# Re-sequencing the self-attention pipeline drain inside the first cross-attention slots on ScalarE and VectorE

A Trainium2 kernel in raw Bass, reviewed for correctness before it was run.

## The reference

~~~python
import numpy as np
import jax
import jax.numpy as jnp
def _softmax(x, axis=-1):
    return jax.nn.softmax(x, axis=axis)
def _gelu(x):
    return jax.nn.gelu(x, approximate=True)
def _silu(x):
    return jax.nn.silu(x)
def _sigmoid(x):
    return jax.nn.sigmoid(x)
def _layernorm(x, axis=-1, eps=1e-05):
    m = jnp.mean(x, axis=axis, keepdims=True)
    v = jnp.var(x, axis=axis, keepdims=True)
    return (x - m) / jnp.sqrt(v + eps)
def _scatter_add(tgt, idx, src, axis=0):
    return tgt.at[idx].add(src)
def _segment_sum(src, seg, n):
    return jax.ops.segment_sum(src, seg, n)
kernel_name = 'mk_decoder_preln_d1_seqx_r4_f8b758'
def setup_inputs(seed: int=0):
    np.random.seed(seed)
    _w = jnp.asarray
    def _rec_inputs():
        import jax
        import jax.numpy as jnp
        _rk = jax.random.key(seed)
        x = -0.0002928 + 1 * jax.random.normal(jax.random.fold_in(_rk, 1), (16, 128, 256), jnp.float32)
        _lenS = 128 - jax.random.randint(jax.random.fold_in(_rk, 7), (16,), 0, max(1, 128 // 4) + 1, jnp.int32)
        _lenS2 = 128 - jax.random.randint(jax.random.fold_in(_rk, 8), (16,), 0, max(1, 128 // 4) + 1, jnp.int32)
        _ctx_512P = jax.random.normal(jax.random.fold_in(_rk, 11), (16, 16, 128), jnp.float32)
        _ctx_512c = jax.random.dirichlet(jax.random.fold_in(_rk, 511), 0.3 * jnp.ones((16,), jnp.float32), (16, 128))
        _ctx_512t = jnp.einsum('bsk,bkd->bsd', _ctx_512c, _ctx_512P)
        _ctx_512t = _ctx_512t * jax.lax.rsqrt(jnp.mean(jnp.square(_ctx_512t)) + 1e-12) * 0.953939
        ctx_512 = -1.52775e-05 + 0.999936 * (_ctx_512t + 0.3 * jax.random.normal(jax.random.fold_in(_rk, 611), (16, 128, 128), jnp.float32))
        return (x, ctx_512)
    x, ctx_512 = _rec_inputs()
    def _L0_attn_setup():
        import jax, jax.numpy as jnp
        import numpy as np
        CLIP_VAL = 8
        FRACTION_BITS = 12
        SCALE = float(2 ** FRACTION_BITS)
        EPS = 1.0 / SCALE
        HEADS = 16
        DIM_HEAD = 64
        def make_fxp(x):
            c = CLIP_VAL - EPS
            x = jnp.clip(x, -c, c)
            return jnp.trunc(x * SCALE) / SCALE
        key = jax.random.key(seed)
        k1, k2, k3, k4 = jax.random.split(key, 4)
        B, N, D = (4, 512, 256)
        inner = HEADS * DIM_HEAD
        x = jax.random.normal(k1, (B, N, D), dtype=jnp.float32)
        w_qkv = jax.random.normal(k2, (3 * inner, D), dtype=jnp.float32) * D ** (-0.5)
        w_proj = jax.random.normal(k3, (D, inner), dtype=jnp.float32) * inner ** (-0.5)
        b_proj = jax.random.normal(k4, (D,), dtype=jnp.float32) * 0.01
        return {'x': x, 'w_qkv': w_qkv, 'w_proj': w_proj, 'b_proj': b_proj}
    _L0_attn_all = _L0_attn_setup()
    _L0_attn_in = {k: v for k, v in _L0_attn_all.items() if k in ('w_qkv', 'w_proj', 'b_proj')}
    del _L0_attn_all
    def _L0_xattn_setup():
        import jax, jax.numpy as jnp
        import numpy as np
        NUM_HEADS = 16
        HEAD_DIM = 64
        Q_DIM = 256
        KV_DIM = 128
        INNER = NUM_HEADS * HEAD_DIM
        key = jax.random.key(seed)
        ks = jax.random.split(key, 7)
        B, N, M = (32, 128, 512)
        q = jax.random.normal(ks[0], (B, N, Q_DIM), dtype=jnp.float32)
        kv = jax.random.normal(ks[1], (B, M, KV_DIM), dtype=jnp.float32)
        Wq = jax.random.normal(ks[2], (Q_DIM, INNER), dtype=jnp.float32) / np.sqrt(Q_DIM)
        Wk = jax.random.normal(ks[3], (KV_DIM, INNER), dtype=jnp.float32) / np.sqrt(KV_DIM)
        Wv = jax.random.normal(ks[4], (KV_DIM, INNER), dtype=jnp.float32) / np.sqrt(KV_DIM)
        Wo = jax.random.normal(ks[5], (INNER, Q_DIM), dtype=jnp.float32) / np.sqrt(INNER)
        bo = jax.random.normal(ks[6], (Q_DIM,), dtype=jnp.float32) * 0.01
        return {'q': q, 'kv': kv, 'Wq': Wq, 'Wk': Wk, 'Wv': Wv, 'Wo': Wo, 'bo': bo}
    _L0_xattn_all = _L0_xattn_setup()
    _L0_xattn_in = {k: v for k, v in _L0_xattn_all.items() if k in ('Wq', 'Wk', 'Wv', 'Wo', 'bo')}
    del _L0_xattn_all
    def _L0_ffn_setup():
        import jax, jax.numpy as jnp
        import numpy as np
        D_MODEL, D_FF, NUM_EXPERTS, RANK, TOP_K = (256, 1024, 8, 16, 2)
        B, S = (8, 512)
        def _expert_ffn(h, wi_w, wo_w, A, Bm):
            inter = jnp.einsum('bsd,fd->bsf', h, wi_w)
            lora = jnp.einsum('bsr,fr->bsf', jnp.einsum('bsd,rd->bsr', h, A), Bm)
            inter = jax.nn.relu(inter + lora)
            return jnp.einsum('bsf,df->bsd', inter, wo_w)
        key = jax.random.key(seed)
        ks = jax.random.split(key, 8)
        hidden_states = jax.random.normal(ks[0], (B, S, D_MODEL), dtype=jnp.float32)
        wi_w = jax.random.normal(ks[1], (D_FF, D_MODEL), dtype=jnp.float32) * (1.0 / np.sqrt(D_MODEL))
        wo_w = jax.random.normal(ks[2], (D_MODEL, D_FF), dtype=jnp.float32) * (1.0 / np.sqrt(D_FF))
        lora_As = jax.random.uniform(ks[3], (NUM_EXPERTS, RANK, D_MODEL), dtype=jnp.float32, minval=-1.0, maxval=1.0) / np.sqrt(D_MODEL)
        lora_Bs = jax.random.normal(ks[4], (NUM_EXPERTS, D_FF, RANK), dtype=jnp.float32) * 0.02
        top_k_indices = jnp.arange(TOP_K, dtype=jnp.int32)
        top_k_values = jax.random.uniform(ks[5], (TOP_K,), dtype=jnp.float32)
        return {'hidden_states': hidden_states, 'wi_w': wi_w, 'wo_w': wo_w, 'lora_As': lora_As, 'lora_Bs': lora_Bs, 'top_k_indices': top_k_indices, 'top_k_values': top_k_values}
    _L0_ffn_all = _L0_ffn_setup()
    _L0_ffn_in = {k: v for k, v in _L0_ffn_all.items() if k in ('wi_w', 'wo_w', 'lora_As', 'lora_Bs', 'top_k_indices', 'top_k_values')}
    del _L0_ffn_all
    return {'x': x, 'ctx_512': ctx_512, 'L0_attn_w_qkv': _L0_attn_in['w_qkv'], 'L0_attn_w_proj': _L0_attn_in['w_proj'], 'L0_attn_b_proj': _L0_attn_in['b_proj'], 'L0_xattn_Wq': _L0_xattn_in['Wq'], 'L0_xattn_Wk': _L0_xattn_in['Wk'], 'L0_xattn_Wv': _L0_xattn_in['Wv'], 'L0_xattn_Wo': _L0_xattn_in['Wo'], 'L0_xattn_bo': _L0_xattn_in['bo'], 'L0_ffn_wi_w': _L0_ffn_in['wi_w'], 'L0_ffn_wo_w': _L0_ffn_in['wo_w'], 'L0_ffn_lora_As': _L0_ffn_in['lora_As'], 'L0_ffn_lora_Bs': _L0_ffn_in['lora_Bs'], 'L0_ffn_top_k_indices': _L0_ffn_in['top_k_indices'], 'L0_ffn_top_k_values': _L0_ffn_in['top_k_values']}
def reference(x, ctx_512, L0_attn_w_qkv, L0_attn_w_proj, L0_attn_b_proj, L0_xattn_Wq, L0_xattn_Wk, L0_xattn_Wv, L0_xattn_Wo, L0_xattn_bo, L0_ffn_wi_w, L0_ffn_wo_w, L0_ffn_lora_As, L0_ffn_lora_Bs, L0_ffn_top_k_indices, L0_ffn_top_k_values):
    import jax
    import jax.numpy as jnp
    def _L0_attn_ref(x, w_qkv, w_proj, b_proj):
        import jax, jax.numpy as jnp
        import numpy as np
        CLIP_VAL = 8
        FRACTION_BITS = 12
        SCALE = float(2 ** FRACTION_BITS)
        EPS = 1.0 / SCALE
        HEADS = 16
        DIM_HEAD = 64
        def make_fxp(x):
            c = CLIP_VAL - EPS
            x = jnp.clip(x, -c, c)
            return jnp.trunc(x * SCALE) / SCALE
        B, N, D = x.shape
        h, d = (HEADS, DIM_HEAD)
        scale = d ** (-0.5)
        qkv = jnp.einsum('bnd,ed->bne', x, w_qkv)
        q, k, v = jnp.split(qkv, 3, axis=-1)
        tohd = lambda t: t.reshape(B, N, h, d).transpose(0, 2, 1, 3)
        q, k, v = (make_fxp(tohd(q)), make_fxp(tohd(k)), make_fxp(tohd(v)))
        dots = make_fxp(jnp.einsum('bhnd,bhmd->bhnm', q, k) * scale)
        attn = make_fxp(jax.nn.softmax(dots, axis=-1))
        attn = make_fxp(attn)
        out = make_fxp(jnp.einsum('bhnm,bhmd->bhnd', attn, v))
        out = out.transpose(0, 2, 1, 3).reshape(B, N, h * d)
        out = make_fxp(jnp.einsum('bne,de->bnd', out, w_proj) + b_proj)
        out = make_fxp(out)
        return out
    def _L0_xattn_ref(q, kv, Wq, Wk, Wv, Wo, bo):
        import jax, jax.numpy as jnp
        import numpy as np
        NUM_HEADS = 16
        HEAD_DIM = 64
        Q_DIM = 256
        KV_DIM = 128
        INNER = NUM_HEADS * HEAD_DIM
        B, N, _ = q.shape
        M = kv.shape[1]
        scale = HEAD_DIM ** (-0.5)
        qh = (q @ Wq).reshape(B, N, NUM_HEADS, HEAD_DIM).transpose(0, 2, 1, 3)
        kh = (kv @ Wk).reshape(B, M, NUM_HEADS, HEAD_DIM).transpose(0, 2, 1, 3)
        vh = (kv @ Wv).reshape(B, M, NUM_HEADS, HEAD_DIM).transpose(0, 2, 1, 3)
        scores = jnp.einsum('bhnd,bhmd->bhnm', qh, kh) * scale
        attn = jax.nn.softmax(scores, axis=-1)
        out = jnp.einsum('bhnm,bhmd->bhnd', attn, vh)
        out = out.transpose(0, 2, 1, 3).reshape(B, N, INNER)
        return out @ Wo + bo
    def _L0_ffn_ref(hidden_states, wi_w, wo_w, lora_As, lora_Bs, top_k_indices, top_k_values):
        import jax, jax.numpy as jnp
        import numpy as np
        D_MODEL, D_FF, NUM_EXPERTS, RANK, TOP_K = (256, 1024, 8, 16, 2)
        B, S = (8, 512)
        def _expert_ffn(h, wi_w, wo_w, A, Bm):
            inter = jnp.einsum('bsd,fd->bsf', h, wi_w)
            lora = jnp.einsum('bsr,fr->bsf', jnp.einsum('bsd,rd->bsr', h, A), Bm)
            inter = jax.nn.relu(inter + lora)
            return jnp.einsum('bsf,df->bsd', inter, wo_w)
        out = jnp.zeros_like(hidden_states)
        for k in range(top_k_values.shape[0]):
            A = jnp.take(lora_As, top_k_indices[k], axis=0)
            Bm = jnp.take(lora_Bs, top_k_indices[k], axis=0)
            out = out + top_k_values[k] * _expert_ffn(hidden_states, wi_w, wo_w, A, Bm)
        return out
    x = x + _L0_attn_ref(_layernorm(x, axis=-1), L0_attn_w_qkv, L0_attn_w_proj, L0_attn_b_proj)
    x = x + _L0_xattn_ref(_layernorm(x, axis=-1), ctx_512, L0_xattn_Wq, L0_xattn_Wk, L0_xattn_Wv, L0_xattn_Wo, L0_xattn_bo)
    x = x + _L0_ffn_ref(_layernorm(x, axis=-1), L0_ffn_wi_w, L0_ffn_wo_w, L0_ffn_lora_As, L0_ffn_lora_Bs, L0_ffn_top_k_indices, L0_ffn_top_k_values)
    return x
_drawn_inputs = setup_inputs
def setup_inputs(seed=0):
    import zlib
    import numpy as np
    out = dict(_drawn_inputs(seed))
    spreads = {}
    factors = {'L0_attn_b_proj': 7.223,
     'L0_xattn_bo': 6.913,
     'L0_ffn_lora_As': 2.825,
     'L0_ffn_lora_Bs': 2.81,
     'L0_ffn_top_k_values': 8.0}
    for name, (base, spread) in spreads.items():
        noise = np.random.default_rng([zlib.crc32(name.encode()), seed]).standard_normal(out[name].shape)
        drawn = base * np.exp(spread * noise) if base else spread * noise
        out[name] = jnp.asarray(drawn.astype(out[name].dtype))
    for name, factor in factors.items():
        out[name] = (out[name] * factor).astype(out[name].dtype)
    return out
~~~

## The kernel before

This version deadlocked:

~~~text
DeadlockException: Deadlock detected!
simulate(): machine quiescent with 14 timeline(s) still parked — deadlock:
  core 0 I-1941: parked on DeviceAcquire { device: Engine { engine: PE, component: WAIT_STAGE }, role: OTHER, parts: DeviceParts { mask: 65535, mode: 0 } }
  core 0 I-1941: parked on SemWait { wait: SyncWait { sync_type: semaphore, id: 121, ant_name: Some("b_q"), wait_mode: sem_ge_imm, wait_value: Some(1), wait_reg: None }, receive_overhead_ns: 29 }
  core 0 I-1942: parked on DeviceAcquire { device: Engine { engine: PE, component: WAIT_STAGE }, role: OTHER, parts: DeviceParts { mask: 65535, mode: 0 } }
  core 0 I-1943: parked on DeviceAcquire { device: Engine { engine: PE, component: WAIT_STAGE }, role: OTHER, parts: DeviceParts { mask: 65535, mode: 0 } }
  core 0 I-1946: parked on DeviceAcquire { device: Engine { engine: PE, component: WAIT_STAGE }, role: OTHER, parts: DeviceParts { mask: 65535, mode: 0 } }
  core 0 I-195: parked on SemWait { wait: SyncWait { sync_type: semaphore, id: 117, ant_name: Some("b_cT"), wait_mode: sem_ge_imm, wait_value: Some(2), wait_reg: None }, receive_overhead_ns: 0 }
  core 0 I-4274: parked on SemWait { wait: SyncWait { sync_type: semaphore, id: 184, ant_name: Some("a_oi"), wait_mode: sem_ge_imm, wait_value: Some(31), wait_reg: None }, receive_overhead_ns: 4 }
[cut]
~~~

Parts that the change does not touch are left out, as marked.

~~~python
import numpy as np
import concourse.bass as bass
from concourse import mybir
from concourse.alu_op_type import AluOpType as ALU
F32 = mybir.dt.float32
F32R = mybir.dt.float32r
BF16 = mybir.dt.bfloat16
I16 = mybir.dt.int16
I32 = mybir.dt.int32
ACT = mybir.ActivationFunctionType
AX = mybir.AxisListType.X
P = 128
B, NT, D = 16, 128, 256
H, DH = 16, 64
E = H * DH
F = 1024
CTX = 128
RANK = 16
GB = 4
G = B // GB
TOK = GB * NT
KD = D // P
NP = H // 2
NF = F // P
FIX = 4096.0
GROW = 1.0 + 2.0 ** -22
LOW = -(8.0 * FIX - 1.0)
EPS = 1e-5
# ... lines 29 to 40 left out
BLOCKS = block_index(8)
def build(nc, x, ctx, w_qkv, w_proj, b_proj, Wq, Wk, Wv, Wo, bo, wi_w, wo_w, lora_As, lora_Bs,
# ... lines 43 to 69 left out
    k_sb = sb("k_sb", [P, 2, TOK], F32)
    e_sb = sb("e_sb", [P, 8, NT], F32)
    p_int = sb("p_int", [P, 8, NT], I16)
    y_sb = sb("y_sb", [P, 2, TOK], F32)
    aT_sb = sb("aT_sb", [P, 8, NT], F32)
    oT_hi = sb("oT_hi", [P, TOK], F32R)
    oT_lo = sb("oT_lo", [P, TOK], F32R)
    sgn = sb("sgn", [P, 2, TOK], BF16)
    ri = sb("ri", [P, 2, TOK], I16)
    near0 = sb("near0", [P, 2, TOK], F32)
    si = sb("si", [P, 2, TOK], I16)
    oi = sb("oi", [P, TOK], I16)
    zi = sb("zi", [P, TOK], I16)
    ident = sb("ident", [P, P], F32)
    ident_b = sb("ident_b", [P, P], BF16)
# ... lines 85 to 89 left out
    mhalf = sb("mhalf", [P, GB], F32)
    sums = sb("sums", [P, 8], F32)
    rsum = sb("rsum", [P, 8], F32)
    rsc = sb("rsc", [P, 8], F32)
    mx = sb("mx", [P, 8], F32)
# ... lines 95 to 123 left out
    banks = [nc.alloc_psum_tensor(f"bank{i}", [P, 512], F32) for i in range(8)]
    y_ps = banks[0:2]
    proj_ps = banks[2:4]
    s_ps = banks[4:6]
    t_ps = banks[6]
    o_ps = banks[7]
    one_ps = banks[2]
# ... lines 131 to 134 left out
    def sem(name):
        names.append(name)
        return nc.alloc_semaphore(name)
# ... lines 138 to 156 left out
    a_blk, a_sgn, a_ri, a_fx = sem("a_blk"), sem("a_sgn"), sem("a_ri"), sem("a_fx")
    a_S, a_y, a_near, a_si, a_clip, a_e = (sem(n) for n in ("a_S", "a_y", "a_near", "a_si", "a_clip", "a_e"))
    a_rs, a_rsc, a_p, a_T, a_aT = (sem(n) for n in ("a_rs", "a_rsc", "a_p", "a_T", "a_aT"))
    a_av, a_onear, a_oi, a_ohi, a_olo, a_pj = (sem(n) for n in ("a_av", "a_onear", "a_oi", "a_ohi", "a_olo", "a_pj"))
    a_z, a_zn, a_zi, a_zf, a_x = (sem(n) for n in ("a_z", "a_zn", "a_zi", "a_zf", "a_x"))
    def wait(eng, s, value):
# ... lines 163 to 165 left out
    PREP = []
# ... lines 167 to 172 left out
    B_CHUNKS = [(Wq.rearrange("(t p) e -> p t e", p=P)[:, i, :], wq_hi[:, i, :], wq_lo[:, i, :]) for i in range(KD)]
# ... lines 174 to 176 left out
    C_PREP = [("up", t, kt) for t in (0, 4) for kt in range(KD)] + [("down", t, None) for t in range(0, NF, 2)]
    C_PREP += [("lb1", t, None) for t in (0, 4)] + [("lb2", t, None) for t in (0, 4)] + [("la", 0, None)]
    with nc.Block() as block:
# ... lines 180 to 218 left out
        def _(pool):
            nc.gpsimd.memset(ident[:, :], 0.0).then_inc(g_const, 1)
            nc.gpsimd.memset(mhalf[:, :], -0.5).then_inc(g_const, 1)
            nc.gpsimd.memset(growth[:, :], FIX * GROW).then_inc(g_const, 1)
            pool.wait_ge(g_const, 3)
            nc.gpsimd.affine_select(out=ident[:, :], in_=ident[:, :], compare_op=ALU.not_equal, fill=1.0,
# ... lines 225 to 231 left out
            def a_weights(n):
                wait(pool, a_rs, n + 1)
                nc.gpsimd.tensor_tensor(rsc[:, :], rsum[:, :], growth[:, :], ALU.mult).then_inc(a_rsc, 1)
                wait(pool, a_T, n)
                wait(pool, a_rsc, n + 1)
                nc.gpsimd.sem_inc(g_tick, 1)
                for t in range(8):
                    i = nc.gpsimd.tensor_scalar(p_int[:, t, :], e_sb[:, t, :], rsc[:, t:t + 1], -0.5,
                                                ALU.mult, ALU.add)
                i.then_inc(a_p, 1)
            def a_slot(g, s, first=False):
                if not (first and s == 0):
                    a_weights(NP * g + s - 1)
# ... lines 245 to 250 left out
            for s in range(NP):
                a_slot(0, s, first=True)
                if s == 1:
                    pool.wait_ge(ld_bhi, 16 * len(B_CHUNKS))
# ... lines 255 to 259 left out
            with pool.Fori(1, G) as g:
                for s in range(NP):
                    a_slot(g, s)
            a_weights(NP * G - 1)
            def b_weights(n):
# ... lines 265 to 267 left out
                for t in range(8):
                    i = nc.gpsimd.tensor_scalar(p_f[:, t, :], e_sb[:, t, :], rsum[:, t:t + 1], 0.0, ALU.mult, ALU.add)
                i.then_inc(b_p, 1)
            def b_slot(g, s, first=False):
# ... lines 272 to 292 left out
        def _(pe):
# ... lines 294 to 339 left out
            def a_transpose(n):
                wait(pe, a_p, n + 1)
                wait(pe, a_aT, n)
                for t in range(8):
                    last = pe.transpose(t_ps[:, t * 64:(t + 1) * 64].bitcast(BF16),
                                        p_int[:, t, :].bitcast(BF16), ident_b[:, :])
                last.then_inc(a_T, 1)
            def a_attend(n, p, v_count):
                wait(pe, a_aT, n + 1)
                wait(pe, a_fx, v_count)
                wait(pe, a_oi, n)
                for b in range(GB):
                    for hh in range(2):
                        h0 = (2 * p + hh) * DH
                        last = pe.matmul(o_ps[hh * DH:(hh + 1) * DH, b * P:(b + 1) * P], v_sb[:, b, h0:h0 + DH],
                                         aT_sb[:, GB * hh + b, :], start=True, stop=True)
                last.then_inc(a_av, 1)
            def project_out(n, p, ready, done, weights, y_free):
                wait(pe, ready, n + 1)
                if p == 0:
                    wait(pe, *y_free)
                for b in range(GB):
                    first = p == 0 and b % 2 == 0
                    last = split3(y_ps[b // 2][:, (b % 2) * D:(b % 2 + 1) * D],
                                  [t[:, b * P:(b + 1) * P] for t in (oT_hi, oT_lo)],
                                  [w[:, p, :] for w in weights], first, p == NP - 1, skip_group_check=True)
                last.then_inc(done, 1)
            def a_scores(n, s, blk):
                wait(pe, a_fx, blk)
                wait(pe, a_y, 2 * n)
                for b in range(GB):
                    for hh in range(2):
# ... lines 372 to 375 left out
                        if b == GB - 1:
                            last.then_inc(a_S, 1)
            def a_slot(g, s, first=False, drain=False):
                n = NP * g + s
                base = block_index(s)
                if s > 0 and not drain:
                    a_block(g, base, s * P, True)
                    a_block(g, base + 1, E + s * P, True)
                lag2 = not (first and s < 2) and not (drain and s >= 2)
                if lag2 and (s > 0 or drain):
                    a_transpose(n - 2)
                if not (first and s < 3):
                    p = (s - 3) % NP
                    project_out(n - 3, p, a_olo, a_pj, (wpT_hi, wpT_lo), (a_z, 2 * g))
                if s == 0 and not drain:
                    a_block(g, base, s * P, True)
                    if lag2:
                        a_transpose(n - 2)
                    a_block(g, base + 1, E + s * P, True)
                if lag2:
                    p = (s - 2) % NP
                    gg = g if s >= 2 else g - 1
# ... lines 398 to 407 left out
            for s in range(NP):
                a_slot(0, s, first=True)
            with pe.Fori(1, G) as g:
                for s in range(NP):
                    a_slot(g, s)
            pe.wait_ge(wb_lo, len(B_CHUNKS))
            def b_block(g, s, what, i=0):
# ... lines 415 to 441 left out
            def b_transpose(n):
                wait(pe, b_p, n + 1)
                if isinstance(n, int) and n == 0:
                    wait(pe, a_aT, NP * G)
                wait(pe, b_pT, n)
                for hh in range(2):
# ... lines 448 to 450 left out
            def b_attend(n, p, v_count):
                wait(pe, b_pT, n + 1)
                wait(pe, b_v, v_count)
                if isinstance(n, int) and n == 0:
                    wait(pe, a_oi, NP * G)
                wait(pe, b_olo, n)
                for b in range(GB):
                    for hh in range(2):
                        h0 = (2 * p + hh) * DH
                        last = pe.matmul(o_ps[hh * DH:(hh + 1) * DH, b * P:(b + 1) * P], v_sb[:, b, h0:h0 + DH],
                                         aT_sb[:, GB * hh + b, :], start=True, stop=True)
                last.then_inc(b_av, 1)
            def b_scores(g, n, s):
# ... lines 464 to 476 left out
            def b_slot(g, s, first=False, drain=False):
                n = NP * g + s
                lag2 = not (first and s < 2) and not (drain and s >= 2)
                if s == 0 and not drain:
                    wait(pe, ld_ctx, 16 * (g + 1))
# ... lines 482 to 485 left out
                def transposes():
                    if first and s < 2:
                        a_transpose(NP * G + s - 2)
                    if lag2:
                        if s == 0:
                            wait(pe, ln_lo, 2 * (G + g) + 2)
                        b_transpose(n - 2)
                def project():
                    if first and s < 3:
                        project_out(NP * G + s - 3, NP + s - 3, a_olo, a_pj, (wpT_hi, wpT_lo), None)
                    else:
                        project_out(n - 3, (s - 3) % NP, b_olo, b_pj, (wo_hi, wo_lo),
                                    (a_z, 2 * G) if first else (b_z, 2 * g))
                def attend():
                    if first and s < 2:
                        a_attend(NP * G + s - 2, NP + s - 2, BLOCKS * (G - 1) + block_index(3) + 4)
                    if lag2:
                        p = (s - 2) % NP
                        gg = g if s >= 2 else g - 1
# ... lines 505 to 559 left out
            def c_slot(g, s, first=False, drain=False):
# ... lines 561 to 576 left out
                if not (first and s < 2):
# ... lines 578 to 581 left out
                    for b in range(GB):
                        last = split3(y_ps[b // 2][:, (b % 2) * D:(b % 2 + 1) * D],
                                      [t[:, b * P:(b + 1) * P] for t in (oT_hi, oT_lo)],
                                      [w[:, p, :] for w in (wdT_hi, wdT_lo)], p == 0 and b % 2 == 0, p == NF - 1,
                                      skip_group_check=True)
                    last.then_inc(c_dn, 1)
                if s == 0 and not drain:
                    wait(pe, ln_lo, 2 * (2 * G + g) + 2)
                    for kt in range(KD):
                        last = split3(low_ps[:, :], [w[:, kt, :] for w in (laT_hi, laT_lo)],
                                      [t[:, kt, :] for t in (xnT_hi, xnT_lo)], kt == 0, kt == KD - 1)
                    last.then_inc(c_t, 1)
                    up()
                if s == NF - 1:
                    normed_T(2 * G + g + 1, lambda: wait(pe, c_tlo, g + 1))
            for s in range(NF):
                c_slot(0, s, first=True)
            with pe.Fori(1, G) as g:
                for s in range(NF):
                    c_slot(g, s)
            for s in range(2):
                c_slot(G, s, drain=True)
        @block.scalar
        def _(act):
            for n, (what, t, kt) in enumerate(PREP):
                act.wait_ge(w_T, n + 1)
                dst = wqkvT_hi[:, kt, t * P:t * P + 512] if what == "qkv" else wpT_hi[:, t:t + 2, :].rearrange("p a d -> p (a d)")
                nc.scalar.activation(dst, banks[n % 8][:, :], ACT.Copy,
                                     scale=FIX * GROW if what == "qkv" else 1.0).then_inc(w_hi, 1)
            def xnT_high(n):
                for kt in range(KD):
                    wait(act, ln_T, 2 * n + kt + 1)
                    nc.scalar.copy(xnT_hi[:, kt, :], proj_ps[kt][:, :]).then_inc(ln_hi, 1)
            def sign_of(g, m):
                wait(act, a_blk, BLOCKS * g + m + 1)
                wait(act, a_ri, BLOCKS * g + m - 1)
                nc.scalar.activation(sgn[:, m % 2, :], proj_ps[m % 2][:, :], ACT.Sign).then_inc(a_sgn, 1)
            def a_slot(g, s, first=False, drain=False):
                n = NP * g + s
                base = block_index(s)
                if not drain:
                    if s > 0:
                        sign_of(g, base)
                        sign_of(g, base + 1)
                lag2 = not (first and s < 2) and not (drain and s >= 2)
                if lag2:
                    wait(act, a_T, n - 1)
                    wait(act, a_av, n - 2)
                    nc.scalar.activation(aT_sb[:, :, :].rearrange("p a t -> p (a t)"), t_ps[:, :].bitcast(I16),
                                         ACT.Copy, scale=1.0 / FIX).then_inc(a_aT, 1)
                if not drain and s == 0:
                    sign_of(g, base)
                    sign_of(g, base + 1)
                if (not (first and s == 0)) and not (drain and s >= 1):
                    wait(act, a_p, n - 1)
                    wait(act, a_rs, n - 1)
                    for i in range(2):
                        wait(act, a_clip, 2 * n - 1 + i)
                        for j in range(4):
                            t = 4 * i + j
                            last = nc.scalar.activation(e_sb[:, t, :], si[:, i, j * P:(j + 1) * P], ACT.Exp,
                                                        scale=1.0 / FIX, accum_out=sums[:, t:t + 1])
                        last.then_inc(a_e, 1)
                if not drain:
                    if s < 4:
                        sign_of(g, base + 2)
                        sign_of(g, base + 3)
                if lag2:
                    wait(act, a_oi, n - 1)
                    wait(act, a_pj, n - 2)
                    nc.scalar.copy(oT_hi[:, :], oi[:, :]).then_inc(a_ohi, 1)
                if not drain:
                    if s == NP - 1:
                        xnT_high(g + 1)
                    for i in range(2):
                        wait(act, a_S, 2 * n + i + 1)
                        wait(act, a_si, 2 * n + i - 1)
                        nc.scalar.copy(y_sb[:, i, :], s_ps[i][:, :]).then_inc(a_y, 1)
            xnT_high(0)
            for s in range(NP):
                a_slot(0, s, first=True)
            with act.Fori(1, G) as g:
                for s in range(NP):
                    a_slot(g, s)
            def b_slot(g, s, first=False, drain=False):
                n = NP * g + s
                lag2 = not (first and s < 2) and not (drain and s >= 2)
                if not drain:
                    if s == 0:
                        wait(act, b_cT, g + 1)
                        nc.scalar.copy(cT_hi[:, :], one_ps[:, :]).then_inc(b_chi, 1)
                    if first and s == 0:
                        a_slot(G, s, drain=True)
                    wait(act, b_S, 2 * n - 2)
                    wait(act, b_blk, BLOCKS * g + block_index(s) + 1)
                    if first and s < 2:
                        wait(act, a_S, 2 * (NP * G + s) - 2)
                    nc.scalar.copy(q_sb[:, s % 2, :], one_ps[:, :]).then_inc(b_q, 1)
                if first and s == 1:
                    a_slot(G, s, drain=True)
                if (not (first and s == 0)) and not (drain and s >= 1):
                    if first and s == 1:
                        wait(act, a_p, NP * G)
                    wait(act, b_p, n - 1)
                    wait(act, b_rs, n - 1)
                    for hh in range(2):
                        wait(act, b_nm, 2 * n - 1 + hh)
                        for t in range(GB * hh, GB * hh + GB):
                            last = nc.scalar.activation(e_sb[:, t, :], s_ps[hh][:, (t % 4) * P:(t % 4 + 1) * P], ACT.Exp,
                                                        bias=neg_max[:, t:t + 1], scale=DH ** -0.5,
                                                        accum_out=sums[:, t:t + 1])
                    last.then_inc(b_e, 1)
                if lag2:
                    wait(act, b_av, n - 1)
                    if first and s == 2:
                        wait(act, a_pj, NP * G)
                    wait(act, b_pj, n - 2)
                    nc.scalar.copy(oT_hi[:, :], o_ps[:, :]).then_inc(b_ohi, 1)
                if s == NP - 1:
                    xnT_high(G + g + 1)
            for s in range(NP):
                b_slot(0, s, first=True)
            with act.Fori(1, G) as g:
                for s in range(NP):
                    b_slot(g, s)
            for s in range(2):
                b_slot(G, s, drain=True)
            act.wait_ge(b_x, 2 * G)
            for n, (what, t, kt) in enumerate(C_PREP):
                act.wait_ge(cw_T, n + 1)
                bank = banks[n % 8]
                if what == "up":
                    last = nc.scalar.copy(wiT_hi[:, kt, t * P:t * P + 512], bank[:, :])
                elif what == "down":
                    last = nc.scalar.copy(wdT_hi[:, t:t + 2, :].rearrange("p a d -> p (a d)"), bank[:, :])
                elif what in ("lb1", "lb2"):
                    last = nc.scalar.copy((lb1T if what == "lb1" else lb2T)[:, t * P:t * P + 512], bank[0:96, :])
                else:
                    for j in range(4):
                        last = nc.scalar.copy(laT_hi[:, :, 32 * j:32 * j + 32],
                                              bank[:, 0:64].rearrange("p (k r) -> p k r", k=KD))
                last.then_inc(cw_hi, 1)
            def c_slot(g, s, first=False, drain=False):
                n = NF * g + s
                if not (first and s < 1) and not (drain and s >= 1):
                    p = (s - 1) % NF
# ... lines 728 to 731 left out
                    wait(act, c_dn, n - 1)
                    nc.scalar.copy(oT_hi[:, :], hid[:, :]).then_inc(c_ghi, 1)
                if s == NF - 1:
                    xnT_high(2 * G + g + 1)
                if s == 0 and not drain:
                    wait(act, c_t, g + 1)
                    nc.scalar.copy(lowT[:, :], low_ps[0:96, :]).then_inc(c_thi, 1)
            for s in range(NF):
                c_slot(0, s, first=True)
# ... lines 741 to 745 left out
        def _(dve):
            V = nc.vector
# ... lines 748 to 774 left out
            for n, (what, t, kt) in enumerate(PREP):
                dve.wait_ge(w_hi, n + 1)
                if what == "qkv":
                    hi, lo = (w[:, kt, t * P:t * P + 512] for w in (wqkvT_hi, wqkvT_lo))
                else:
                    hi, lo = (w[:, t:t + 2, :].rearrange("p a d -> p (a d)") for w in (wpT_hi, wpT_lo))
                V.scalar_tensor_tensor(lo, banks[n % 8][:, :], FIX * GROW if what == "qkv" else 1.0,
                                       hi.bitcast(F32), ALU.mult, ALU.subtract).then_inc(w_lo, 1)
            dve.wait_ge(ld_b, 16)
            dve.wait_ge(ld_xr, 48)
            V.tensor_scalar(bias_a[:, :], bias_a[:, :], FIX, None, ALU.mult).then_inc(idb, 1)
            def xnT_low(n):
                for kt in range(KD):
                    wait(dve, ln_hi, 2 * n + kt + 1)
                    V.tensor_tensor(xnT_lo[:, kt, :], proj_ps[kt][:, :], xnT_hi[:, kt, :].bitcast(F32),
                                    ALU.subtract).then_inc(ln_lo, 1)
            def fix_blocks(g, m, dsts, scales):
                for i in range(2):
                    wait(dve, a_sgn, BLOCKS * g + m + i + 1)
                    wait(dve, a_fx, BLOCKS * g + m + i - 1)
                    V.scalar_tensor_tensor(ri[:, i, :], sgn[:, i, :], -0.5, proj_ps[i][:, :],
                                           ALU.mult, ALU.add).then_inc(a_ri, 1)
                for i in range(2):
                    wait(dve, a_ri, BLOCKS * g + m + i + 1)
                    V.tensor_scalar(dsts[i], ri[:, i, :], LOW, scales[i], ALU.max, ALU.mult).then_inc(a_fx, 1)
            def qk(g, s, n):
                wait(dve, a_S, 2 * n - 2)
                m = block_index(s)
                fix_blocks(g, m, (q_sb[:, s % 2, :], k_sb[:, s % 2, :]), (1.0 / (FIX * DH ** 0.5), 1.0))
            def a_out(n):
                wait(dve, a_av, n + 1)
                V.tensor_scalar(near0[:, 0, :], o_ps[:, :], 0.5, -0.5, ALU.min, ALU.max).then_inc(a_onear, 1)
                wait(dve, a_onear, n + 1)
                V.scalar_tensor_tensor(oi[:, :], o_ps[:, :], GROW, near0[:, 0, :], ALU.mult,
                                       ALU.subtract).then_inc(a_oi, 1)
            def a_low(n):
                wait(dve, a_ohi, n + 1)
                V.tensor_tensor(oT_lo[:, :], oi[:, :], oT_hi[:, :].bitcast(F32), ALU.subtract).then_inc(a_olo, 1)
            def y_out(g):
                wait(dve, a_pj, NP * g)
                dve.wait_ge(wb_lo, len(B_CHUNKS))
                bias = bias_a[:, :].rearrange("p (a d) -> p a d", a=1).broadcast_to([P, 2, D])
                for j in range(2):
                    V.tensor_tensor(raw_b[:, j * TOK:(j + 1) * TOK].rearrange("p (a d) -> p a d", a=2),
                                    y_ps[j][:, :].rearrange("p (a d) -> p a d", a=2), bias, ALU.add).then_inc(a_z, 1)
            def fix_y(g, j, part):
                z, near = raw_b[:, j * TOK:(j + 1) * TOK], near0[:, j, :]
                count = 2 * (g - 1) + j + 1
                if part == 0:
                    wait(dve, a_z, count)
                    V.tensor_scalar(near, z, 0.5, -0.5, ALU.min, ALU.max).then_inc(a_zn, 1)
                    wait(dve, a_zn, count)
                    wait(dve, a_zf, count - 1)
                    V.scalar_tensor_tensor(zi[:, :], z, GROW, near, ALU.mult, ALU.subtract).then_inc(a_zi, 1)
                else:
                    wait(dve, a_zi, count)
                    V.tensor_scalar(z, zi[:, :], LOW, 1.0 / FIX, ALU.max, ALU.mult).then_inc(a_zf, 1)
                    wait(dve, a_zf, count)
                    if j == 1:
                        wait(dve, a_x, 2 * g - 1)
                    add_rows(g - 1, j, z, a_x)
            def between_groups(g, s, first, drain):
                if s == 1 and not drain:
                    norm_stats(g + 1, (g + 1) % G)
                if s == 2 and not drain:
                    norm_moments()
                if not first:
                    for slot, j, part in ((3, 0, 0), (4, 0, 1), (6, 1, 0), (7, 1, 1)):
                        if s == slot or drain and s == 2:
                            fix_y(g, j, part)
                if s in (3, 5) and not drain:
                    norm_apply(g + 1, (g + 1) % G, (ln_T, 2 * g + 2), (0, 1) if s == 3 else (2, 3))
            def a_slot(g, s, first=False, drain=False):
                n = NP * g + s
                base = block_index(s)
                lag2 = not (first and s < 2) and not (drain and s >= 2)
                if not drain:
                    if s == 2:
                        wait(dve, ln_bn, g + 2)
                    qk(g, s, n)
                if lag2:
                    a_out(n - 2)
                if (not (first and s == 0)) and not (drain and s >= 1):
                    wait(dve, a_e, 2 * n)
                    wait(dve, a_p, n - 1)
                    V.reciprocal(rsum[:, :], sums[:, :]).then_inc(a_rs, 1)
                if not drain and s < 4:
                    if s == 0 and not first:
                        wait(dve, a_av, NP * g - 4)
                    if s == 2:
                        wait(dve, a_av, NP * g)
                    fix_blocks(g, base + 2, [v_sb[:, j % 4, 512 * (j // 4):512 * (j // 4) + 512]
                                             for j in (2 * s, 2 * s + 1)], (1.0, 1.0))
                if s == 2 and not first:
                    y_out(g)
                if lag2:
                    a_low(n - 2)
                if s == NP - 1:
                    xnT_low(g + 1)
                if not drain:
                    for i in range(2):
                        wait(dve, a_y, 2 * n + i + 1)
                        V.tensor_scalar(near0[:, i, :], y_sb[:, i, :], 0.5, -0.5, ALU.min, ALU.max).then_inc(a_near, 1)
                    for i in range(2):
                        wait(dve, a_near, 2 * n + i + 1)
                        V.scalar_tensor_tensor(si[:, i, :], y_sb[:, i, :], GROW, near0[:, i, :], ALU.mult,
                                               ALU.subtract).then_inc(a_si, 1)
                    for i in range(2):
                        wait(dve, a_si, 2 * n + i + 1)
                        V.tensor_scalar(si[:, i, :], si[:, i, :], LOW, None, ALU.max).then_inc(a_clip, 1)
                between_groups(g, s, first, drain)
            xnT_low(0)
            for s in range(NP):
                a_slot(0, s, first=True)
            with dve.Fori(1, G) as g:
                for s in range(NP):
                    a_slot(g, s)
            dve.wait_ge(ld_bb, 16)
            def b_v_rows(g, s, i):
                j = 2 * s + i
                wait(dve, b_blk, BLOCKS * g + block_index(s) + 2 + 2 * i)
                V.tensor_copy(v_sb[:, j % 4, 512 * (j // 4):512 * (j // 4) + 512], one_ps[:, :]).then_inc(b_v, 1)
            def b_k_rows(g, s):
                n = NP * g + s
                if isinstance(n, int) and n < 2:
                    wait(dve, a_S, 2 * (NP * G + s) - 2)
                wait(dve, b_S, 2 * n - 2)
                wait(dve, b_blk, BLOCKS * g + block_index(s) + (3 if s < 4 else 2))
                V.tensor_copy(k_sb[:, s % 2, :], one_ps[:, :]).then_inc(b_k, 1)
            def b_slot(g, s, first=False, drain=False):
                n = NP * g + s
                lag2 = not (first and s < 2) and not (drain and s >= 2)
                if not drain:
                    if s == 0:
                        wait(dve, b_chi, g + 1)
                        V.tensor_tensor(cT_lo[:, :], one_ps[:, :], cT_hi[:, :].bitcast(F32), ALU.subtract).then_inc(b_clo, 1)
                    if s == 4:
                        wait(dve, ln_bn, G + g + 2)
                if first and s == 0:
                    a_slot(G, 0, drain=True)
                if first:
                    for slot, j, part in ((3, 0, 0), (4, 0, 1), (5, 1, 0), (6, 1, 1)):
                        if s == slot:
                            fix_y(G, j, part)
                if (not (first and s == 0)) and not (drain and s >= 1):
                    for hh in range(2):
                        wait(dve, b_S, 2 * n - 1 + hh)
                        half = slice(GB * hh, GB * hh + GB)
                        V.reduce_max(mx[:, half], s_ps[hh][:, :].rearrange("p (a t) -> p a t", a=GB), AX).then_inc(b_mx, 1)
                    for hh in range(2):
                        half = slice(GB * hh, GB * hh + GB)
                        wait(dve, b_mx, 2 * n - 1 + hh)
                        V.tensor_scalar(neg_max[:, half], mx[:, half], -DH ** -0.5, None, ALU.mult).then_inc(b_nm, 1)
                if first and s == 1:
                    b_v_rows(g, s, 0)
                    a_out(NP * G - 1)
                    b_k_rows(g, s)
                    a_low(NP * G - 1)
                if lag2:
                    wait(dve, b_T, n - 1)
                    if first and s == 2:
                        wait(dve, a_av, NP * G)
                    wait(dve, b_av, n - 2)
                    for hh in range(2):
                        i = V.tensor_copy(aT_sb[:, GB * hh:GB * hh + GB, :].rearrange("p a t -> p (a t)"),
                                          pT_ps[hh][:, :])
                    i.then_inc(b_pT, 1)
                if s == 4 and not drain:
                    norm_moments()
                if not drain:
                    av, count = (a_av, NP * G) if first else (b_av, NP * g)
                    if s == 0:
                        wait(dve, av, count - 4)
                    if s == 2:
                        wait(dve, av, count)
                    if s < 4 and not (first and s == 1):
                        b_v_rows(g, s, 0)
                    if not (first and s == 1):
                        b_k_rows(g, s)
                if first and s == 2:
                    y_out(G)
                if (not (first and s == 0)) and not (drain and s >= 1):
                    wait(dve, b_e, n)
                    if first and s == 1:
                        wait(dve, a_p, NP * G)
                    wait(dve, b_p, n - 1)
                    V.reciprocal(rsum[:, :], sums[:, :]).then_inc(b_rs, 1)
                if not drain and s < 4:
                    b_v_rows(g, s, 1)
                if lag2:
                    wait(dve, b_ohi, n - 1)
                    V.tensor_tensor(oT_lo[:, :], o_ps[:, :], oT_hi[:, :].bitcast(F32), ALU.subtract).then_inc(b_olo, 1)
                if s == 2 and not first:
                    wait(dve, b_pj, NP * g)
                    bias = bias_b[:, :].rearrange("p (a d) -> p a d", a=1).broadcast_to([P, 2, D])
                    for j in range(2):
                        V.tensor_tensor(near0[:, j, :].rearrange("p (a d) -> p a d", a=2),
                                        y_ps[j][:, :].rearrange("p (a d) -> p a d", a=2), bias, ALU.add).then_inc(b_z, 1)
                if not first:
                    for j in range(2):
                        if s == 4 + j or drain and s == 2:
                            wait(dve, b_z, 2 * g)
                            if j == 1:
                                wait(dve, b_x, 2 * g - 1)
                            add_rows(g - 1, j, near0[:, j, :], b_x)
                if not drain and s in (1, 3):
                    norm_stats(G + g + 1, (g + 1) % G, (0, 1) if s == 1 else (2, 3))
                if not drain and s in (5, 6):
                    norm_apply(G + g + 1, (g + 1) % G, (ln_T, 2 * (G + g) + 2), (0, 1) if s == 5 else (2, 3))
                if first and s == 7:
                    wait(dve, a_x, 2 * G)
                if s == NP - 1:
                    xnT_low(G + g + 1)
            for s in range(NP):
                b_slot(0, s, first=True)
            with dve.Fori(1, G) as g:
                for s in range(NP):
                    b_slot(g, s)
            for s in range(3):
                b_slot(G, s, drain=True)
            dve.wait_ge(ld_top, 16)
            dve.wait_ge(b_x, 2 * G)
            for n, (what, t, kt) in enumerate(C_PREP):
# ... lines 998 to 1014 left out
            def c_slot(g, s, first=False, drain=False):
# ... lines 1016 to 1023 left out
                if not (first and s < 1) and not (drain and s >= 1):
# ... lines 1025 to 1029 left out
                    wait(dve, c_ghi, n)
                    V.tensor_tensor(oT_lo[:, :], hid[:, :], oT_hi[:, :].bitcast(F32), ALU.subtract).then_inc(c_glo, 1)
                if not drain and s == 0:
                    wait(dve, c_thi, g + 1)
# ... lines 1034 to 1057 left out
INPUTS = ["x", "ctx_512", "L0_attn_w_qkv", "L0_attn_w_proj", "L0_attn_b_proj", "L0_xattn_Wq", "L0_xattn_Wk",
          "L0_xattn_Wv", "L0_xattn_Wo", "L0_xattn_bo", "L0_ffn_wi_w", "L0_ffn_wo_w", "L0_ffn_lora_As",
          "L0_ffn_lora_Bs", "L0_ffn_top_k_indices", "L0_ffn_top_k_values"]
def kernel(**inputs):
# ... lines 1062 to 1065 left out
    for name in INPUTS:
        a = np.ascontiguousarray(inputs[name])
        arrays[f"in_{name}"] = a
        args.append(nc.dram_tensor(f"in_{name}", a.shape, mybir.dt.from_np(a.dtype), kind="ExternalInput").ap())
    out = nc.dram_tensor("out", (B, NT, D), F32, kind="ExternalOutput").ap()
# ... lines 1071 to 1074 left out
~~~

## The change

The last two self-attention head pairs (indices 30 and 31) are finished while the first cross-attention slots already run. The former whole-slot drain calls are split into helpers (`a_weightsT`, `a_exp`, `a_high`, `a_recip`). These are placed individually so that the evacuations of the shared projection bank (`b_q`, `b_v`, `b_k`) come before any step that needs a later attend from TensorE. The arithmetic and the main self-attention loop are meant to stay the same.

~~~diff
--- before.py
+++ after.py
@@ -615,42 +615,48 @@
             def sign_of(g, m):
                 wait(act, a_blk, BLOCKS * g + m + 1)
                 wait(act, a_ri, BLOCKS * g + m - 1)
                 nc.scalar.activation(sgn[:, m % 2, :], proj_ps[m % 2][:, :], ACT.Sign).then_inc(a_sgn, 1)
+            def a_weightsT(n):
+                wait(act, a_T, n + 1)
+                wait(act, a_av, n)
+                nc.scalar.activation(aT_sb[:, :, :].rearrange("p a t -> p (a t)"), t_ps[:, :].bitcast(I16),
+                                     ACT.Copy, scale=1.0 / FIX).then_inc(a_aT, 1)
+            def a_exp(n):
+                wait(act, a_p, n)
+                wait(act, a_rs, n)
+                for i in range(2):
+                    wait(act, a_clip, 2 * n + 1 + i)
+                    for j in range(4):
+                        t = 4 * i + j
+                        last = nc.scalar.activation(e_sb[:, t, :], si[:, i, j * P:(j + 1) * P], ACT.Exp,
+                                                    scale=1.0 / FIX, accum_out=sums[:, t:t + 1])
+                    last.then_inc(a_e, 1)
+            def a_high(n):
+                wait(act, a_oi, n + 1)
+                wait(act, a_pj, n)
+                nc.scalar.copy(oT_hi[:, :], oi[:, :]).then_inc(a_ohi, 1)
             def a_slot(g, s, first=False, drain=False):
                 n = NP * g + s
                 base = block_index(s)
                 if not drain:
                     if s > 0:
                         sign_of(g, base)
                         sign_of(g, base + 1)
-                lag2 = not (first and s < 2) and not (drain and s >= 2)
+                lag2 = not (first and s < 2)
                 if lag2:
-                    wait(act, a_T, n - 1)
-                    wait(act, a_av, n - 2)
-                    nc.scalar.activation(aT_sb[:, :, :].rearrange("p a t -> p (a t)"), t_ps[:, :].bitcast(I16),
-                                         ACT.Copy, scale=1.0 / FIX).then_inc(a_aT, 1)
+                    a_weightsT(n - 2)
                 if not drain and s == 0:
                     sign_of(g, base)
                     sign_of(g, base + 1)
-                if (not (first and s == 0)) and not (drain and s >= 1):
-                    wait(act, a_p, n - 1)
-                    wait(act, a_rs, n - 1)
-                    for i in range(2):
-                        wait(act, a_clip, 2 * n - 1 + i)
-                        for j in range(4):
-                            t = 4 * i + j
-                            last = nc.scalar.activation(e_sb[:, t, :], si[:, i, j * P:(j + 1) * P], ACT.Exp,
-                                                        scale=1.0 / FIX, accum_out=sums[:, t:t + 1])
-                        last.then_inc(a_e, 1)
+                if not (first and s == 0):
+                    a_exp(n - 1)
                 if not drain:
                     if s < 4:
                         sign_of(g, base + 2)
                         sign_of(g, base + 3)
                 if lag2:
-                    wait(act, a_oi, n - 1)
-                    wait(act, a_pj, n - 2)
-                    nc.scalar.copy(oT_hi[:, :], oi[:, :]).then_inc(a_ohi, 1)
+                    a_high(n - 2)
                 if not drain:
                     if s == NP - 1:
                         xnT_high(g + 1)
                     for i in range(2):
@@ -670,16 +676,18 @@
                     if s == 0:
                         wait(act, b_cT, g + 1)
                         nc.scalar.copy(cT_hi[:, :], one_ps[:, :]).then_inc(b_chi, 1)
                     if first and s == 0:
-                        a_slot(G, s, drain=True)
+                        a_weightsT(NP * G - 2)
                     wait(act, b_S, 2 * n - 2)
                     wait(act, b_blk, BLOCKS * g + block_index(s) + 1)
                     if first and s < 2:
                         wait(act, a_S, 2 * (NP * G + s) - 2)
                     nc.scalar.copy(q_sb[:, s % 2, :], one_ps[:, :]).then_inc(b_q, 1)
+                if first and s == 0:
+                    a_exp(NP * G - 1)
                 if first and s == 1:
-                    a_slot(G, s, drain=True)
+                    a_weightsT(NP * G - 1)
                 if (not (first and s == 0)) and not (drain and s >= 1):
                     if first and s == 1:
                         wait(act, a_p, NP * G)
                     wait(act, b_p, n - 1)
@@ -690,8 +698,10 @@
                             last = nc.scalar.activation(e_sb[:, t, :], s_ps[hh][:, (t % 4) * P:(t % 4 + 1) * P], ACT.Exp,
                                                         bias=neg_max[:, t:t + 1], scale=DH ** -0.5,
                                                         accum_out=sums[:, t:t + 1])
                     last.then_inc(b_e, 1)
+                if first and s < 2:
+                    a_high(NP * G + s - 2)
                 if lag2:
                     wait(act, b_av, n - 1)
                     if first and s == 2:
                         wait(act, a_pj, NP * G)
@@ -806,8 +816,12 @@
                 V.tensor_scalar(near0[:, 0, :], o_ps[:, :], 0.5, -0.5, ALU.min, ALU.max).then_inc(a_onear, 1)
                 wait(dve, a_onear, n + 1)
                 V.scalar_tensor_tensor(oi[:, :], o_ps[:, :], GROW, near0[:, 0, :], ALU.mult,
                                        ALU.subtract).then_inc(a_oi, 1)
+            def a_recip(n):
+                wait(dve, a_e, 2 * n + 2)
+                wait(dve, a_p, n)
+                V.reciprocal(rsum[:, :], sums[:, :]).then_inc(a_rs, 1)
             def a_low(n):
                 wait(dve, a_ohi, n + 1)
                 V.tensor_tensor(oT_lo[:, :], oi[:, :], oT_hi[:, :].bitcast(F32), ALU.subtract).then_inc(a_olo, 1)
             def y_out(g):
@@ -853,12 +867,10 @@
                         wait(dve, ln_bn, g + 2)
                     qk(g, s, n)
                 if lag2:
                     a_out(n - 2)
-                if (not (first and s == 0)) and not (drain and s >= 1):
-                    wait(dve, a_e, 2 * n)
-                    wait(dve, a_p, n - 1)
-                    V.reciprocal(rsum[:, :], sums[:, :]).then_inc(a_rs, 1)
+                if not (first and s == 0):
+                    a_recip(n - 1)
                 if not drain and s < 4:
                     if s == 0 and not first:
                         wait(dve, a_av, NP * g - 4)
                     if s == 2:
@@ -909,10 +921,8 @@
                         wait(dve, b_chi, g + 1)
                         V.tensor_tensor(cT_lo[:, :], one_ps[:, :], cT_hi[:, :].bitcast(F32), ALU.subtract).then_inc(b_clo, 1)
                     if s == 4:
                         wait(dve, ln_bn, G + g + 2)
-                if first and s == 0:
-                    a_slot(G, 0, drain=True)
                 if first:
                     for slot, j, part in ((3, 0, 0), (4, 0, 1), (5, 1, 0), (6, 1, 1)):
                         if s == slot:
                             fix_y(G, j, part)
@@ -924,13 +934,8 @@
                     for hh in range(2):
                         half = slice(GB * hh, GB * hh + GB)
                         wait(dve, b_mx, 2 * n - 1 + hh)
                         V.tensor_scalar(neg_max[:, half], mx[:, half], -DH ** -0.5, None, ALU.mult).then_inc(b_nm, 1)
-                if first and s == 1:
-                    b_v_rows(g, s, 0)
-                    a_out(NP * G - 1)
-                    b_k_rows(g, s)
-                    a_low(NP * G - 1)
                 if lag2:
                     wait(dve, b_T, n - 1)
                     if first and s == 2:
                         wait(dve, a_av, NP * G)
@@ -946,12 +951,15 @@
                     if s == 0:
                         wait(dve, av, count - 4)
                     if s == 2:
                         wait(dve, av, count)
-                    if s < 4 and not (first and s == 1):
+                    if s < 4:
                         b_v_rows(g, s, 0)
-                    if not (first and s == 1):
-                        b_k_rows(g, s)
+                    b_k_rows(g, s)
+                if first and s < 2:
+                    a_out(NP * G + s - 2)
+                if first and s == 0:
+                    a_recip(NP * G - 1)
                 if first and s == 2:
                     y_out(G)
                 if (not (first and s == 0)) and not (drain and s >= 1):
                     wait(dve, b_e, n)
@@ -960,8 +968,10 @@
                     wait(dve, b_p, n - 1)
                     V.reciprocal(rsum[:, :], sums[:, :]).then_inc(b_rs, 1)
                 if not drain and s < 4:
                     b_v_rows(g, s, 1)
+                if first and s < 2:
+                    a_low(NP * G + s - 2)
                 if lag2:
                     wait(dve, b_ohi, n - 1)
                     V.tensor_tensor(oT_lo[:, :], o_ps[:, :], oT_hi[:, :].bitcast(F32), ALU.subtract).then_inc(b_olo, 1)
                 if s == 2 and not first:
~~~

## The check

The check is the build for the chip, then a run in the instruction-level simulator with its race detector on. The run must end, and the outputs must be finite and agree with the reference within bounds. The ways it can end:

A. it passes
B. a data race: two accesses to the same memory (SBUF, PSUM or DRAM) that nothing orders, a PSUM bank conflict among them
C. a semaphore race: a wait that different increments can meet, or an increment or clear that is not ordered with a wait and can change what the wait sees
D. deadlock or hang: instructions wait on each other for ever, whether the build finds the cycle, the simulator stops, or the run times out
E. NaN or inf turns up in an output or on the way
F. wrong values: finite, but they differ from the reference by more than the check allows
G. a read of memory that was never written or still holds another tile's data, or an access out of bounds
H. the build refuses the kernel: no space, an operand or instruction that the hardware rules do not allow, or a check of the builder such as low-precision accumulation
I. the chip stops the program with an error

## The review, before the run

Constants: NP=8 and G=4, so self-attention ends at 32 pairs. The change affects only ACT and DVE order in `b_slot(0, 0..1)`.

**Old cycle.** ACT sat at `a_oi >= 31` before its q copy, while PE sat at `b_q >= 1` before attend(30). In the old drain, the `a_T >= 31` wait came before that `a_oi` wait. The trace therefore shows that transpose(30) does not sit behind PE's `b_q` wait. Keeping `a_weightsT(NP * G - 2)` ahead of q is safe.

**Slot 0.**
- ACT runs cT_hi, weightsT(30) (a_T 31, a_av 30), q, exp(31) (a_p 31, a_rs 31, a_clip 63/64), then high(30) (a_oi 31, a_pj 30).
- DVE runs cT_lo, v0, k, a_out(30) (a_av 31), recip(31) (a_e 64), v1, then low(30) (a_ohi 31).
- PE can pass v0 on b_q 1, k on b_v 1 and v1 on b_k 1. attend(30) needs a_aT 31 and a_oi 30, and project(29) needs a_olo 30. None of these depends on a later step.
- Pool's weights(31) gets a_rs 32 from recip(31).

**Slot 1.**
- transpose(31) needs a_p 32 and a_aT 31, both reached from slot 0.
- ACT copies q first, so v0 is released. weightsT(31) then needs a_T 32 and a_av 31, and yields a_aT 32 for attend(31).
- DVE's k evacuation now precedes a_out(31). This works whether PE attends before or after k, because attend(31) needs only a_aT 32, a_oi 31 and finished V.
- exp(0) needs b_nm 2 and a_p 32. high(31) needs a_oi 32 and a_pj 31. low(31) gives a_olo 32.

**Slot 2.** project(31) gives a_pj 32, which releases `y_out(G)` and a_z 8. b_transpose(0) has b_p 1 and a_aT 32. No cycle found.

**Buffers in flight.**
- `aT_sb`: weightsT(n) waits a_av n; the first DVE copy waits a_av 32. Safe.
- `t_ps`: transpose(n) waits a_aT n; b_transpose(0) waits 32. Safe.
- `oT_hi`/`oT_lo`: high(n) waits a_pj n, which implies a_olo n. low(n) follows through a_ohi. The first B copy waits a_pj 32. Safe.
- `oi`: low(n-1) precedes a_out(n) in DVE order and has waited a_ohi n, so ACT's read is finished. The read in low(n) follows the write through a_oi then a_ohi. Safe.
- `o_ps`: attend(n) waits a_oi n; b_attend(0) waits 32. No same-bank overlap.
- `e_sb`, `sums`, `rsum`: exp(31) waits a_p 31 and a_rs 31. exp(0) and its reciprocal wait a_p 32. Safe.
- `q_sb`/`k_sb`: slots 0 and 1 wait a_S 62 and 64. Safe.
- `v_sb`: slots 0 and 1 overwrite columns 0–511 after a_av 28, while attends 30 and 31 read heads 12–15, from column 768. Slot 2 waits a_av 32. Safe.
- `near0`: used only by DVE, with the `a_onear` wait between its write and read.

**Lost work.** The removed DVE drain did a_out(30), recip(31) and low(30); its `between_groups` call at s=0 did nothing. The removed ACT drains did weightsT(30)/exp(31)/high(30) and weightsT(31)/high(31). Each now appears once, so totals stay at a_aT 32, a_e 64, a_rs 32, a_oi 32, a_ohi 32 and a_olo 32.

**Loop counts.** Inside Fori the helpers give the same values: 2(n-1)+1+i = 2n-1+i and 2(n-1)+2 = 2n. The change adds no operands, shapes or dtypes, so numerics do not change here.

**Least trusted place.** PE's `b_slot` body is not shown. If it issued the next slot's q block before attend, PE would wait b_v 2 while DVE waits a_av 31 ahead of v1. The slot structure and `b_blk` numbering make that unlikely. The old run stopped at this transition, so that trace says nothing about later stages, including the `fix_y(G, ...)` overlap. The visible counts there (a_z 7/8, a_zf, a_x 7) agree.

Chances: A 0.68, B 0.10, C 0.02, D 0.09, E 0.01, F 0.07, G 0.01, H 0.01, I 0.01.

Forecast: A

## The result

The version passed the check.

## Why

The numbers are NP = 8 and G = 4, so the last self-attention pairs are 30 and 31. Their remaining ACT and DVE steps before the output projection run in cross-attention slots 0 and 1; `project_out(31)` and `y_out(G)` run in slot 2.

**The earlier cycle, in code order.** In the old slot 0, ACT reached `wait(act, a_oi, n - 1)` with n = 32, which is a_oi 31. That stood before the q copy that increments `b_q`. DVE reaches a_oi 31 in `a_out(30)`, behind `wait(dve, a_av, n + 1)`, which is a_av 31. PE raises a_av to 31 in `a_attend(30)`.

The trace shows PE parked on `b_q` with `wait_value: Some(1)` and another instruction parked on `a_oi` with `Some(31)`. PE's `a_attend(31)` also waits for 31, but PE is already stopped at b_q, so the second waiter is ACT. PE waits for ACT's q copy, ACT waits for DVE's `a_out(30)`, and DVE waits for an attend that PE has not issued. The DVE link is read from the code, because the trace is cut before any DVE line.

**What breaks it.** ACT now runs `a_weightsT(NP * G - 2)`, then the q copy, then `a_exp(NP * G - 1)`, and only later `a_high(NP * G + s - 2)`. The wait for a_oi 31 stands behind b_q 1. Keeping `a_weightsT(30)` in front of q is safe. In the old run ACT had already passed that step when it parked on a_oi, so a_T 31 arrived without b_q.

DVE now runs `b_v_rows(g, s, 0)` and `b_k_rows(g, s)` before `a_out(NP * G + s - 2)`. By the `b_blk` counts, PE fills the shared bank `one_ps` in the order q, v, k, second v. A variant with only `a_out(30)` left ahead of the first v copy was not run.

**Counts.** Exactly the removed work comes back.
- `a_weightsT` runs for 30 and 31, so a_aT ends at 32.
- `a_exp(31)` waits a_clip 63 and 64 and brings a_e to 64.
- `a_recip(31)` waits for a_e 64 and brings a_rs to 32. Without it, Pool's `a_weights(31)` would wait for ever at a_rs 32.
- `a_out`, `a_high` and `a_low` run for 30 and 31, so a_oi, a_ohi and a_olo end at 32. `project_out(31)` needs a_olo 32.

**Reuse while in flight.**
- `e_sb` and `sums`: the first cross-attention exp overwrites both. It waits a_p 32, which follows a_rs 32, so `a_recip(31)` and Pool have finished reading.
- `aT_sb`: `a_weightsT(31)` waits a_av 31, and the first DVE copy waits a_av 32.
- `o_ps`: the first `b_attend` waits a_oi 32.
- `oT_hi`: `a_high(31)` waits a_pj 31, and the first cross-attention copy waits a_pj 32.
- `v_sb`: slots 0 and 1 write columns 0–511 after a_av 28. Attends 30 and 31 read from column 768.

**Not settled.** PE's slot order is mostly left out. The pass shows that `a_attend(30)` does not depend on the second v copy, which DVE issues after waiting for a_av 31. No run separates the ACT moves from the DVE moves, so it is not shown that both were needed. The margin to the error bounds is not shown.

## On a chip

What is shown here leaves open how far the simulator pass covers the exponential. The Trainium skill's page "ScalarE: Activation LUTs" reports a measured `exp` error of up to 165 ULP on trn2 for inputs in [1, 2), and this kernel puts self-attention softmax weights on a 1/4096 grid, so a small difference could move a weight by a whole step. Nothing shown says whether the simulator reproduces that table or how much room the bounds leave.

## The review in hindsight

The forecast was right. The deciding step was to place each engine's waits for slots 0 and 1 in code order with real values, and to use the old trace twice. It gave the cycle through b_q 1 and a_oi 31. Because ACT had got as far as a_oi, it also cleared `a_weightsT(30)`, the one drain step still ahead of the q copy.

The review also compared the removed drain calls with the new helper calls item by item and confirmed the totals of 32 and 64. That closed the risk of a lost increment.

The place it trusted least was PE's left-out slot body. Its worry was that PE might wait for b_v 2 before issuing attend(30), while DVE waits for a_av 31 ahead of the second v copy. The visible lines could not close that; the pass does.

## What to carry to other kernels

When the tail of one pipeline is folded into the head of the next, write out each in-order engine's waits with numbers. Check that no engine waits for a late result before it releases a shared bank that the producer of that result needs first. A deadlock trace also shows what was already passed: steps ahead of an engine's first parked wait did not block in that run. Check that nothing they wait for has moved in the new order. When a whole-slot drain call is split into helpers, tally every increment that the old call made against the new calls.
